# Latent projection: rotary rows copied into the first group's tiles by the engines instead of DMA, and the second batch's rotation finished later on VectorE and GpSimd

A Trainium2 kernel in raw Bass, reviewed for correctness before it was run.

## The reference

~~~python
import numpy as np
import jax
import jax.numpy as jnp
def _softmax(x, axis=-1):
    return jax.nn.softmax(x, axis=axis)
def _gelu(x):
    return jax.nn.gelu(x, approximate=True)
def _silu(x):
    return jax.nn.silu(x)
def _sigmoid(x):
    return jax.nn.sigmoid(x)
def _layernorm(x, axis=-1, eps=1e-05):
    m = jnp.mean(x, axis=axis, keepdims=True)
    v = jnp.var(x, axis=axis, keepdims=True)
    return (x - m) / jnp.sqrt(v + eps)
def _scatter_add(tgt, idx, src, axis=0):
    return tgt.at[idx].add(src)
def _segment_sum(src, seg, n):
    return jax.ops.segment_sum(src, seg, n)
kernel_name = 'mk_hybrid_d1_jaxref_r8_95f911'
def setup_inputs(seed: int=0):
    np.random.seed(seed)
    _w = jnp.asarray
    def _L0_attn_a_setup():
        import jax, jax.numpy as jnp
        import numpy as np
        import math
        D_MODEL, D_C, D_R, NH = (128, 128, 32, 16)
        HD = D_MODEL // NH
        B, T = (2, 256)
        def _rope_tables(T, d_R):
            inv_freq = 1.0 / 10000.0 ** (jnp.arange(0, d_R, 2, dtype=jnp.float32) / d_R)
            t = jnp.arange(T, dtype=jnp.float32)
            freqs = jnp.outer(t, inv_freq)
            return (jnp.cos(freqs), jnp.sin(freqs))
        def _rotary_apply(x, cos, sin):
            d = x.shape[-1]
            x1, x2 = (x[..., :d // 2], x[..., d // 2:])
            return jnp.concatenate([x1 * cos - x2 * sin, x2 * cos + x1 * sin], axis=-1)
        key = jax.random.key(seed)
        ks = jax.random.split(key, 8)
        s = lambda fan_in: 1.0 / math.sqrt(fan_in)
        return {'x': jax.random.normal(ks[0], (B, T, D_MODEL), jnp.float32), 'W_kv_down': jax.random.normal(ks[1], (D_MODEL, D_C), jnp.float32) * s(D_MODEL), 'W_k_up': jax.random.normal(ks[2], (D_C, D_MODEL), jnp.float32) * s(D_C), 'W_v_up': jax.random.normal(ks[3], (D_C, D_MODEL), jnp.float32) * s(D_C), 'W_q': jax.random.normal(ks[4], (D_MODEL, D_MODEL), jnp.float32) * s(D_MODEL), 'W_q_rope': jax.random.normal(ks[5], (D_MODEL, D_R), jnp.float32) * s(D_MODEL), 'W_k_rope': jax.random.normal(ks[6], (D_C, D_R), jnp.float32) * s(D_C), 'W_o': jax.random.normal(ks[7], (D_MODEL, D_MODEL), jnp.float32) * s(D_MODEL)}
    _L0_attn_a_in = _L0_attn_a_setup()
    def _L0_attn_b_setup():
        import jax, jax.numpy as jnp
        import numpy as np
        NUM_HEADS = 16
        USE_MASKING = True
        NEG_INF = -1000000000.0
        key = jax.random.key(seed)
        k1, k2 = jax.random.split(key)
        B, S, D = (2, 256, 128)
        x = jax.random.normal(k1, (B, S, D), dtype=jnp.float32)
        qkv_weights = jax.random.normal(k2, (D, 3 * D), dtype=jnp.float32) * (1.0 / np.sqrt(D))
        return {'x': x, 'qkv_weights': qkv_weights}
    _L0_attn_b_in = _L0_attn_b_setup()
    def _L0_ffn_setup():
        import jax, jax.numpy as jnp
        import numpy as np
        DIM = 128
        NUM_EXPERTS = 8
        HIDDEN = 512
        CAP_FACTOR = 2.0
        B, S = (4, 256)
        key = jax.random.key(seed)
        ks = jax.random.split(key, 6)
        scale_r = 1.0 / np.sqrt(DIM)
        scale_1 = 1.0 / np.sqrt(DIM)
        scale_2 = 1.0 / np.sqrt(HIDDEN)
        return {'x': jax.random.normal(ks[0], (B, S, DIM), dtype=jnp.float32), 'router_w': jax.random.uniform(ks[1], (NUM_EXPERTS, DIM), jnp.float32, -scale_r, scale_r), 'w1': jax.random.uniform(ks[2], (NUM_EXPERTS, DIM, HIDDEN), jnp.float32, -scale_1, scale_1), 'b1': jax.random.uniform(ks[3], (NUM_EXPERTS, HIDDEN), jnp.float32, -scale_1, scale_1), 'w2': jax.random.uniform(ks[4], (NUM_EXPERTS, HIDDEN, DIM), jnp.float32, -scale_2, scale_2), 'b2': jax.random.uniform(ks[5], (NUM_EXPERTS, DIM), jnp.float32, -scale_2, scale_2)}
    _L0_ffn_in = _L0_ffn_setup()
    _d = {'L0_attn_a_x': _L0_attn_a_in['x'], 'L0_attn_a_W_kv_down': _L0_attn_a_in['W_kv_down'], 'L0_attn_a_W_k_up': _L0_attn_a_in['W_k_up'], 'L0_attn_a_W_v_up': _L0_attn_a_in['W_v_up'], 'L0_attn_a_W_q': _L0_attn_a_in['W_q'], 'L0_attn_a_W_q_rope': _L0_attn_a_in['W_q_rope'], 'L0_attn_a_W_k_rope': _L0_attn_a_in['W_k_rope'], 'L0_attn_a_W_o': _L0_attn_a_in['W_o'], 'L0_attn_b_qkv_weights': _L0_attn_b_in['qkv_weights'], 'L0_ffn_router_w': _L0_ffn_in['router_w'], 'L0_ffn_w1': _L0_ffn_in['w1'], 'L0_ffn_b1': _L0_ffn_in['b1'], 'L0_ffn_w2': _L0_ffn_in['w2'], 'L0_ffn_b2': _L0_ffn_in['b2']}
    _x0 = _d['L0_attn_a_x']
    _d['L0_attn_a_x'] = jax.random.normal(jax.random.fold_in(jax.random.key(seed), 1), (2, 1024, 128), dtype=_x0.dtype)
    del _x0
    return _d
def reference(L0_attn_a_x, L0_attn_a_W_kv_down, L0_attn_a_W_k_up, L0_attn_a_W_v_up, L0_attn_a_W_q, L0_attn_a_W_q_rope, L0_attn_a_W_k_rope, L0_attn_a_W_o, L0_attn_b_qkv_weights, L0_ffn_router_w, L0_ffn_w1, L0_ffn_b1, L0_ffn_w2, L0_ffn_b2):
    def _L0_attn_a_ref(x, W_kv_down, W_k_up, W_v_up, W_q, W_q_rope, W_k_rope, W_o):
        import jax, jax.numpy as jnp
        import numpy as np
        import math
        D_MODEL, D_C, D_R, NH = (128, 128, 32, 16)
        HD = D_MODEL // NH
        B, T = (2, 256)
        def _rope_tables(T, d_R):
            inv_freq = 1.0 / 10000.0 ** (jnp.arange(0, d_R, 2, dtype=jnp.float32) / d_R)
            t = jnp.arange(T, dtype=jnp.float32)
            freqs = jnp.outer(t, inv_freq)
            return (jnp.cos(freqs), jnp.sin(freqs))
        def _rotary_apply(x, cos, sin):
            d = x.shape[-1]
            x1, x2 = (x[..., :d // 2], x[..., d // 2:])
            return jnp.concatenate([x1 * cos - x2 * sin, x2 * cos + x1 * sin], axis=-1)
        Bb, Tt, _ = x.shape
        cos, sin = _rope_tables(Tt, D_R)
        cos = cos[None]
        sin = sin[None]
        c_kv = x @ W_kv_down
        k_rope = _rotary_apply(c_kv @ W_k_rope, cos, sin)
        k = (c_kv @ W_k_up).reshape(Bb, Tt, NH, HD)
        v = (c_kv @ W_v_up).reshape(Bb, Tt, NH, HD)
        q = (x @ W_q).reshape(Bb, Tt, NH, HD)
        q_rope = _rotary_apply(x @ W_q_rope, cos, sin)
        scale = math.sqrt(HD + D_R)
        scores = jnp.einsum('bqhd,bkhd->bhqk', q, k)
        scores = scores + jnp.einsum('bqr,bkr->bqk', q_rope, k_rope)[:, None]
        scores = scores / scale
        causal = jnp.triu(jnp.ones((Tt, Tt), dtype=bool), k=1)
        scores = jnp.where(causal[None, None], -jnp.inf, scores)
        w = jax.nn.softmax(scores, axis=-1)
        attn = jnp.einsum('bhqk,bkhd->bqhd', w, v).reshape(Bb, Tt, D_MODEL)
        return attn @ W_o
    def _L0_attn_b_ref(x, qkv_weights):
        import jax, jax.numpy as jnp
        import numpy as np
        NUM_HEADS = 16
        USE_MASKING = True
        NEG_INF = -1000000000.0
        B, S, D = x.shape
        H = NUM_HEADS
        Dh = D // H
        qkv = jnp.einsum('bsd,de->bse', x, qkv_weights)
        qkv = qkv.reshape(-1, 3 * D)
        pre_q = qkv[:, 0 * D:1 * D].reshape(-1, S, H, Dh)
        pre_k = qkv[:, 1 * D:2 * D].reshape(-1, S, H, Dh)
        pre_v = qkv[:, 2 * D:3 * D].reshape(-1, S, H, Dh)
        q = jnp.transpose(pre_q, (0, 2, 1, 3)).reshape(-1, S, Dh)
        v = jnp.transpose(pre_v, (0, 2, 1, 3)).reshape(-1, S, Dh)
        k = jnp.transpose(pre_k, (0, 2, 3, 1)).reshape(-1, S, Dh)
        scale = jnp.asarray(np.sqrt(Dh), dtype=x.dtype)
        a = jnp.einsum('aib,ajb->aij', q, k) / scale
        if USE_MASKING:
            tril = jnp.tril(jnp.ones((S, S), dtype=x.dtype))[None]
            a = tril * a + NEG_INF * (1.0 - tril)
        a = jax.nn.softmax(a, axis=-1)
        heads = jnp.einsum('aij,ajb->aib', a, v)
        heads = heads.reshape(-1, H, S, Dh)
        heads = jnp.transpose(heads, (0, 2, 1, 3)).reshape(-1, S, D)
        return heads
    def _L0_ffn_ref(x, router_w, w1, b1, w2, b2):
        import jax, jax.numpy as jnp
        import numpy as np
        DIM = 128
        NUM_EXPERTS = 8
        HIDDEN = 512
        CAP_FACTOR = 2.0
        B, S = (4, 256)
        Bz, Sz, Dz = x.shape
        E = router_w.shape[0]
        capacity = max(1, int(Sz * CAP_FACTOR / E) + 1)
        scores = jax.nn.softmax(jnp.einsum('bsd,ed->bse', x, router_w), axis=-1)
        scores_t = jnp.swapaxes(scores, 1, 2)
        gate_vals, sel_idx = jax.lax.top_k(scores_t, capacity)
        b_idx = jnp.arange(Bz)[:, None, None]
        tokens = x[b_idx, sel_idx]
        h = jnp.einsum('becd,edh->bech', tokens, w1) + b1[None, :, None, :]
        h = jax.nn.gelu(h, approximate=False)
        y = jnp.einsum('bech,ehd->becd', h, w2) + b2[None, :, None, :]
        gated = y * gate_vals[..., None]
        out = jnp.zeros_like(x).at[b_idx, sel_idx].add(gated)
        return out
    x = L0_attn_a_x
    x = x + _L0_attn_a_ref(_layernorm(x, axis=-1), L0_attn_a_W_kv_down, L0_attn_a_W_k_up, L0_attn_a_W_v_up, L0_attn_a_W_q, L0_attn_a_W_q_rope, L0_attn_a_W_k_rope, L0_attn_a_W_o)
    x = x + _L0_ffn_ref(_layernorm(x, axis=-1), L0_ffn_router_w, L0_ffn_w1, L0_ffn_b1, L0_ffn_w2, L0_ffn_b2)
    x = x + _L0_attn_b_ref(_layernorm(x, axis=-1), L0_attn_b_qkv_weights)
    x = x + _L0_ffn_ref(_layernorm(x, axis=-1), L0_ffn_router_w, L0_ffn_w1, L0_ffn_b1, L0_ffn_w2, L0_ffn_b2)
    return x
_drawn_inputs = setup_inputs
def setup_inputs(seed=0):
    import zlib
    import numpy as np
    out = dict(_drawn_inputs(seed))
    spreads = {}
    factors = {'L0_ffn_b1': 4.541, 'L0_ffn_b2': 3.28}
    for name, (base, spread) in spreads.items():
        noise = np.random.default_rng([zlib.crc32(name.encode()), seed]).standard_normal(out[name].shape)
        drawn = base * np.exp(spread * noise) if base else spread * noise
        out[name] = jnp.asarray(drawn.astype(out[name].dtype))
    for name, factor in factors.items():
        out[name] = (out[name] * factor).astype(out[name].dtype)
    return out
~~~

## The kernel before

This version passed the check below.

Parts that the change does not touch are left out, as marked.

~~~python
from contextlib import ExitStack
import concourse.bass as bass
import numpy as np
from concourse import mybir
ALU = mybir.AluOpType
ACT = mybir.ActivationFunctionType
AX = mybir.AxisListType
F32 = mybir.dt.float32
BF16 = mybir.dt.bfloat16
F16 = mybir.dt.float16
U32 = mybir.dt.uint32
I32 = mybir.dt.int32
F32R = mybir.dt.float32r
P = 128
B, T, D = 2, 1024, 128
NT = B * T // P
NH, HD, DR = 16, 8, 32
CH = 512
NCH = B * T // CH
TPC = CH // P
NE, HID = 8, 512
HB = HID // P
CAPACITY = max(1, int(T * 2.0 / NE) + 1)
EPS = 1e-5
GUESS = float(0x5F3759DF)
GH = 4
NG = NH // GH
GROUPS = B * NG
VW = 32
QSLOT, KSLOT = (0, 0, 1), (0, 1, 0)
NBUF = 3
WAYS, STRIP = 4, 64
KB, MB = len(QSLOT) * HD, STRIP - 1
R2 = len(QSLOT) * DR
M0 = R2 + len(QSLOT) * HD
NEG = -1.0e30
QT = T // P
SETS = [[(0,), (1, 3), (2,)], [(0,), (1,), (2,), (3,), (4,), (5, 7), (6,)]]
HALVES = [(0, 0), (0, 1)] + [(n, c) for n in range(1, GROUPS) for c in (1, 0)]
NU = [len(SETS[c]) * GH for n, c in HALVES]
UNIT0 = [sum(NU[:i]) for i in range(len(NU) + 1)]
SET0 = [sum(len(SETS[c]) for n, c in HALVES[:i]) for i in range(len(HALVES) + 1)]
LAST = {n: max(i for i, half in enumerate(HALVES) if half[0] == n) for n in range(GROUPS)}
FIRST = {n: min(i for i, half in enumerate(HALVES) if half[0] == n) for n in range(GROUPS)}
NST, NPT = 3, 4
# ... lines 46 to 72 left out
PIECES = [pieces_early(), pieces_late()]
TURN = [(j, len(PIECES[c])) for j, (n, c) in enumerate(HALVES)]
LEAD = 17000
TURN_AFTER = 2
EARLY = 5
FIRST_BESIDE = 1
COPY_O, TURN_O = {"a": 5, "b": 9}, {"a": 8, "b": 11}
BURST = {"a": [[(-2, -1), (0,), ()], [(-2, -1), (0,), (), (1, 2), (), (3, 4), ()]],
         "b": [[(-2,), (-1,), (0,)], [(-2,), (-1,), (0,), (1,), (2,), (3,), (4,)]]}
FIRST_BURST = [(), (), (0, 1)]
# ... lines 83 to 106 left out
BESIDE = beside_table()
BITS = range(29, -1, -1)
SLOTS = 2 * P
EDGE = SLOTS
FIRST_SPLIT = 4
FAR = 65536.0
COLS = SLOTS + 2
META = 6
NRING = 4
WORK = B * NE
TILES = (2, 0, 1, 3, 4, 5, 6, 7)
HELD = {t: slice(P if t == QT - 1 else 0, P if t == 0 else SLOTS if t == 1 else COLS) for t in TILES}
PROJECT = {(len(HALVES) - 2, 12): 0, (len(HALVES) - 2, 18): 1}
COPIED = {(i, v + 3): c for (i, v), c in PROJECT.items()}
PROJECTED = {(i, v + 4): c for (i, v), c in PROJECT.items()}
# ... lines 122 to 135 left out
RINGS = {kind: ring_table(kind) for kind in "ab"}
# ... lines 137 to 155 left out
def constants(nc, ctx, m, a):
    sem = lambda name: ctx.enter_context(nc.semaphore(name))
    made, counted = sem("c_made"), sem("c_counted")
    with ExitStack() as local:
        sb = lambda name, shape, dt: local.enter_context(nc.sbuf_tensor(name, shape, dt))
        slot_i = sb("slot_i", [P, COLS], I32)
        tile_i, place_i = sb("tile_i", [P, NT], I32), sb("place_i", [P, NT], I32)
        def load_rope(eng, i, src):
            swapped = m.w_rope[:, i, 1, :].rearrange("p (s r) -> p s r", s=2)
            eng.dma_start(m.w_rope[:, i, 0, :], src).then_inc(m.weights_in, 16)
            eng.dma_start(swapped[:, 0, :], src[:, DR // 2:DR]).then_inc(m.weights_in, 16)
            eng.dma_start(swapped[:, 1, :], src[:, 0:DR // 2]).then_inc(m.weights_in, 16)
        with nc.Block() as block:
            @block.sync
# ... lines 170 to 236 left out
def chunk_norm_vector(dve, m, s, c):
    for t in chunk_tiles(c):
        dve.tensor_scalar(m.xn[:, t, :], m.x[:, t, :], m.mv[:, t, 0:1], m.sc[:, 2, t:t + 1],
                          ALU.subtract, ALU.mult).then_inc(s.xn_by_vector, 1)
def chunk_join(dve, m, s, c):
    rows = slice(c * TPC, (c + 1) * TPC)
# ... lines 243 to 264 left out
IDLE = {"project": {"a": 0, "b": 0}, "attend": {"a": 12, "b": 10}, "piece": 2, "search": 4, "end": 60, "turn": [(0, 0, 10, 0), (4, 4, 22, 0)],
        "logits": [(8, 6, 3, 3), (4, 4, 3, 3)]}
def keep_busy(pe, m, to, count):
    for _ in range(count):
        pe.matmul(to.rearrange("p (a w) -> p a w", a=2), m.ident_b[:, :], m.mask_s[:, :, :], start=True, stop=True,
                  skip_group_check=True)
def load_group(eng, m, kind, n, loaded, sides="kq"):
    if kind == "b":
        for side, t in ((side, {"k": m.k2, "q": m.q2}[side][n % WAYS]) for side in sides):
# ... lines 274 to 288 left out
def project_stage(nc, ctx, m, a, kind, sb, loaded):
    k = f"p{kind}"
    sem = lambda name: ctx.enter_context(nc.semaphore(f"{k}_{name}"))
    latent = kind == "a"
    s = NormSemaphores(sem, [0]) if latent else m.next_norm
    turned, xt_ready = sem("turned"), sem("xt_ready")
    mm, copied, split = sem("mm"), sem("copied"), sem("split")
    chain, first, ones_set = sem("chain"), sem("first"), sem("ones_set")
    stored_q, stored_k = ([sem(f"stored_{side}{b}") for b in range(B)] for side in "qk")
    if latent:
        rope_in, tab_in = [sem(f"rope_in_{side}") for side in "qk"], sem("tab_in")
        fuse_mm, fused = sem("fuse_mm"), sem("fused")
    per = 3 if latent else 2
    xn_ps, one_ps, q_ps, k_ps, v_ps = m.banks[:, 0:2, :], m.banks[:, 2, :], m.banks[:, 3, :], m.banks[:, 4, :], m.banks[:, 5, :]
    q_hl, k_hl = m.q_hl, m.k_hl
    wq = sb("wq", [P, D], F32)
    if latent:
        rw, b2, b1 = m.ot[0:NE, 2 * P:3 * P], m.ot[32:32 + NE, 2 * P:3 * P], m.ot[0:NE * HB, 3 * P:4 * P]
        wk, wv, wr, w_kv_t = (sb(f"w{n}", [P, D], F32) for n in ("k", "v", "r", "kv_t"))
        r_ps = [m.banks[:, 6 + i, :] for i in range(2)]
        rot_all, tab_all = sb("rot", [P, 2, CH], F32), sb("tab", [P, T], F32)
        turns, rot, tab = rot_all[:, 0, :], rot_all[0:2 * DR, 1, :], tab_all[:, :]
        r_hl = m.q2[2][0:2 * DR, :, :].rearrange("p (i b) t -> p i (b t)", i=2)
    n_mm = 4 if latent else 3
    parts = len(KSLOT)
    stores_q = [len(QSLOT) * (NG - 1), len(QSLOT) * (NG + 1)]
    stored_r = sem("stored_r") if latent else None
    stores_k = [parts * (NG - 1), parts * (NG + 1)]
    as_rows = lambda w: w.rearrange("p (g d h) -> p g d h", g=NG, h=GH)
    by_row = lambda w: w.rearrange("p (g h d) -> p g d h", g=NG, h=GH)
    def k_dst(c, part):
        if latent:
            return k_hl[:, part, c * CH:(c + 1) * CH]
        b, s0, n = c * CH // T, (c * CH % T) // HD, CH // HD
        return k_hl[:, part, b * T:(b + 1) * T].rearrange("p (b s) -> p b s", b=HD)[:, :, s0:s0 + n]
    def k_src():
        return k_ps if latent else k_ps.rearrange("p (s b) -> p b s", b=HD)
    def vector(dve):
# ... lines 327 to 338 left out
        for c in range(NCH):
            tok = slice(c * CH, (c + 1) * CH)
            dve.wait_ge(first, 2 * c + 1)
            dve.tensor_tensor(q_hl[:, 1, tok], q_ps, q_hl[:, 0, tok].bitcast(F32), ALU.subtract
                              ).then_inc(split, 1)
            dve.wait_ge(first, 2 * c + 2)
            dve.tensor_tensor(k_dst(c, 1), k_src(), k_dst(c, 0).bitcast(F32), ALU.subtract).then_inc(split, 1)
            if latent:
                dve.wait_ge(mm, n_mm * c + 3)
                if c == 0:
                    dve.wait_ge(tab_in, 16)
                pos = slice(c * CH % T, c * CH % T + CH)
                link(dve.tensor_tensor(turns, r_ps[c % 2], tab[:, pos], ALU.mult))
                link(dve.tensor_tensor(rot, turns[0:2 * DR, :], turns[2 * DR:, :], ALU.add))
                link(dve.tensor_copy(r_hl[:, 0, tok], rot))
                dve.tensor_tensor(r_hl[:, 1, tok], rot, r_hl[:, 0, tok].bitcast(F32), ALU.subtract
                                  ).then_inc(split, 1)
                if c == 1:
                    dve.wait_ge(m.late_in, 96)
                    dve.tensor_copy(m.peers[:, :, :], m.ot[:, 0:2 * P].rearrange("p (k n) -> p k n", k=2))
                    dve.wait_ge(m.rows_turned, 3)
                    dve.tensor_copy(m.rw_t[:, :], one_ps[:, 0:NE])
                    dve.tensor_copy(m.b2_t[:, :], one_ps[:, P:P + NE])
                    dve.tensor_copy(m.b1_t[:, :], one_ps[:, 2 * P:2 * P + NE * HB]).then_inc(m.rows_turned, 1)
    def rope_rows(eng, i, to, slots):
        for s, part in enumerate(slots):
            eng.dma_start(to[DR * s:DR * (s + 1), 0, :].bitcast(F32),
                          r_hl[DR * i:DR * (i + 1), part, 0:T].bitcast(F32)).then_inc(rope_in[i], 16)
    def scalar(act):
        if latent:
            act.dma_start(tab, a["rope"].rearrange("k p t -> (k p) t")).then_inc(tab_in, 16)
            act.wait_ge(fuse_mm, 1)
            act.activation(w_kv_t[:, :], one_ps[:, 0:P], ACT.Copy).then_inc(fused, 1)
            act.wait_ge(m.weights_in, 160)
            for sw in range(2):
                act.activation(wr[:, 2 * sw * DR:(2 * sw + 1) * DR], m.w_rope[:, 0, sw, :], ACT.Copy).then_inc(fused, 1)
            act.wait_ge(fuse_mm, 2)
            act.activation(as_rows(wk[:, :]), by_row(one_ps[:, P:2 * P]), ACT.Copy).then_inc(fused, 1)
            act.activation(wv[:, :], one_ps[:, 2 * P:3 * P], ACT.Copy).then_inc(fused, 1)
            for sw in range(2):
                act.activation(wr[:, (2 * sw + 1) * DR:(2 * sw + 2) * DR], one_ps[:, 3 * P + sw * DR:3 * P + (sw + 1) * DR],
                               ACT.Copy).then_inc(fused, 1)
        def take(c):
            act.wait_ge(turned, c + 1)
            act.activation(m.xt[:, c * CH:(c + 1) * CH], xn_ps[:, c % 2, :], ACT.Copy).then_inc(xt_ready, 1)
        take(0)
        if latent:
            chunk_norm(act, m, s, 1, 2)
        for c in range(NCH):
            tok = slice(c * CH, (c + 1) * CH)
            base = n_mm * c
            act.wait_ge(mm, base + 1)
            act.activation(q_hl[:, 0, tok], q_ps, ACT.Copy).then_inc(first, 1)
            act.wait_ge(mm, base + 2)
            act.activation(k_dst(c, 0), k_src(), ACT.Copy).then_inc(first, 1)
            if c + 2 < NCH:
                chunk_norm(act, m, s, c + 2, 4)
            if c + 1 < NCH:
                take(c + 1)
            if latent and c == 2:
                act.wait_ge(split, 2 * per)
                rope_rows(act, 1, m.k2[0], KSLOT)
            act.wait_ge(mm, n_mm * (c + 1))
            act.activation(m.v[:, c * TPC:(c + 1) * TPC, :],
                           v_ps.rearrange("p (t n) -> p t n", t=TPC), ACT.Copy).then_inc(copied, 1)
    def tensor(pe):
        def turn(c):
            for i in range(TPC):
                s.wait_xn(pe, c * TPC + i)
                if c >= 2 and i == 0:
                    pe.wait_ge(xt_ready, c - 1)
                last = pe.transpose(xn_ps[:, c % 2, i * P:(i + 1) * P], m.xn[:, c * TPC + i, :], m.ident[:, :])
            last.then_inc(turned, 1)
        if latent:
            pe.wait_ge(m.weights_in, 160)
            pe.transpose(one_ps[:, 0:P], m.w_kv[:, :], m.ident[:, :]).then_inc(fuse_mm, 1)
            pe.wait_ge(fused, 1)
            for at, w in ((1, m.w_k), (2, m.w_v)):
                pe.matmul(one_ps[:, at * P:(at + 1) * P], w_kv_t[:, :], w[:, :], start=True, stop=True)
            pe.matmul(one_ps[:, 3 * P:3 * P + 2 * DR], w_kv_t[:, :], m.w_rope[:, 1, :, :].rearrange("p s r -> p (s r)"),
                      start=True, stop=True).then_inc(fuse_mm, 1)
        keep_busy(pe, m, one_ps[:, 0:2 * P], IDLE["project"][kind])
        turn(0)
        for c in range(NCH):
# ... lines 423 to 425 left out
            if c:
                pe.wait_ge(split, per * (c - 1) + 1)
            if c == 0:
                pe.wait_ge(ones_set if latent else chain, 1)
# ... lines 430 to 435 left out
            if c:
                pe.wait_ge(split, per * (c - 1) + 2)
            pe.matmul(k_ps, wk[:, :] if latent else m.w_qkv[:, D:2 * D], xt, start=True, stop=True).then_inc(mm, 1)
            if latent:
                if c >= 2:
                    pe.wait_ge(split, per * (c - 1))
                pe.matmul(r_ps[c % 2], wr[:, :], xt, start=True, stop=True).then_inc(mm, 1)
            if c:
                pe.wait_ge(copied, c)
# ... lines 445 to 457 left out
    def gpsimd(pool):
# ... lines 459 to 462 left out
        else:
# ... lines 464 to 467 left out
            for q, k in zip(m.q2, m.k2):
                link(pool.memset(q[:, :, :].bitcast(F32), 0.0))
                link(pool.memset(k[:, :, :].bitcast(F32), 1.0))
    def store_q(sp, b, groups, done):
        for g in groups:
            for s, part in enumerate(QSLOT):
# ... lines 474 to 476 left out
    def store_k(sp, b, groups, done):
        for g in groups:
            rows = k_hl[g * GH * HD:(g + 1) * GH * HD, :, b * T:(b + 1) * T].bitcast(F32)
            for s, part in enumerate(KSLOT):
                to = m.scratch["k"][b * NG + g, s, :, :]
                if latent:
                    sp.dma_start(to.rearrange("d (h t) -> (d h) t", h=GH), rows[:, part, :]).then_inc(done, 16)
                else:
                    sp.dma_start(to.rearrange("b (p s) -> p b s", p=GH * HD),
                                 rows[:, part, :].rearrange("p (b s) -> p b s", b=HD)).then_inc(done, 16)
    def store_r(sp, b, done):
        if latent:
            for s in range(len(QSLOT)):
                for i, part in enumerate((QSLOT[s], KSLOT[s])):
                    sp.dma_start(m.scratch["r"][b, i, s, :, :],
                                 r_hl[DR * i:DR * (i + 1), part, b * T:(b + 1) * T].bitcast(F32)).then_inc(done, 16)
    def sync(sp):
        if latent:
            for i, t in enumerate(m.k2):
                sp.dma_start(t[M0:M0 + 1, :, :].rearrange("o h (q t) -> o (h q) t", t=P).bitcast(F32), m.ones[0:GH * QT, :]
                             ).then_inc(loaded[i], 16)
            sp.dma_start(m.ot[:, 0:2 * P].rearrange("p (k n) -> p k n", k=2), a["peers"].rearrange("k p n -> p k n")).then_inc(m.late_in, 16)
            sp.dma_start(rw, a["router_w"]).then_inc(m.late_in, 16)
            sp.dma_start(b1, a["b1"].rearrange("e (j p) -> (e j) p", p=P)).then_inc(m.late_in, 16)
            sp.dma_start(b2, a["b2"]).then_inc(m.late_in, 16)
        sp.wait_ge(split, per + 1)
        store_q(sp, 0, [0], stored_q[1])
        sp.wait_ge(split, per + 2)
        store_k(sp, 0, [0], stored_k[1])
        if latent:
            sp.wait_ge(split, 2 * per)
            rope_rows(sp, 0, m.q2[0], QSLOT)
        else:
            sp.wait_ge(ones_set, 2)
        sp.wait_ge(stored_q[1], 16 * len(QSLOT))
        load_group(sp, m, kind, 0, loaded, "q")
        sp.wait_ge(stored_k[1], 16 * len(KSLOT))
        load_group(sp, m, kind, 0, loaded, "k")
        store_q(sp, 0, range(1, NG), stored_q[0])
        if latent:
            sp.wait_ge(split, per * NCH)
            store_r(sp, 1, stored_r)
            store_q(sp, 1, range(NG // 2), stored_q[1])
    def first_keys(act):
        store_k(act, 0, range(1, NG), stored_k[0])
        if latent:
            store_q(act, 1, range(NG // 2, NG), stored_q[1])
    def second_group(sp):
        sp.wait_ge(stored_q[0], 16 * stores_q[0])
        sp.wait_ge(stored_k[0], 16 * stores_k[0])
        if not latent:
            sp.wait_ge(ones_set, 2 * WAYS)
        load_group(sp, m, kind, 1, loaded)
    def second_batch(sp):
        if not latent:
            sp.wait_ge(split, per * NCH)
            store_q(sp, 1, range(NG), stored_q[1])
        store_k(sp, 1, range(NG), stored_k[1])
    stage = Stage()
    stage.vector, stage.scalar, stage.tensor, stage.gpsimd, stage.sync = vector, scalar, tensor, gpsimd, sync
    stage.stored_q, stage.stores_q, stage.stored_k, stage.stores_k = stored_q, stores_q, stored_k, stores_k
    if latent:
        stage.rope_in, stage.stored_r = rope_in, stored_r
    stage.copied, stage.split, stage.splits = copied, split, per * NCH
    stage.first_keys, stage.second_group, stage.second_batch = first_keys, second_group, second_batch
    return stage
def attention_stage(nc, ctx, m, a, kind, sb, loaded, before, norm):
    k = f"t{kind}"
    latent = kind == "a"
    sem = lambda name: ctx.enter_context(nc.semaphore(f"{k}_{name}"))
    scale = float(1.0 / np.sqrt(HD + DR)) if latent else float(1.0 / np.sqrt(HD))
    NH2 = len(HALVES)
    RING = RINGS[kind]
    m_in = [sem(f"m_in{i}") for i in range(2)]
    v_ready = sem("v_ready")
# ... lines 552 to 579 left out
    def head_rows(t, n, h, columns, with_max):
# ... lines 581 to 583 left out
        return t[n % WAYS][at:at + MB + with_max, h // 2, columns]
    def m_rows(eng, j, heads=range(GH)):
        n, c = HALVES[j]
        eng.wait_ge(ring_done, RING[TURN[j]] + 1)
        for h in heads:
            columns = slice(c * CH, (c + 1) * CH)
            at = h % 2 * STRIP + MB
            row = q2[n % NBUF][M0:M0 + 1, h, columns] if latent else q2[n % WAYS][at:at + 1, h // 2, columns]
            eng.dma_start(row.rearrange("o (q t) -> o q t", t=P).bitcast(F32),
                          mt[j % 2][TPC * h:TPC * (h + 1), :].bitcast(F32)).then_inc(m_in[j % 2], 16)
    def load_matrix(eng, e):
        if e:
            eng.wait_ge(w_low, e)
        eng.dma_start(m.w_raw[:, :], a["w1"][e, :, :]).then_inc(w_raw_in, 16)
    def store_matrix(eng, e):
        eng.wait_ge(w_low, e + 1)
        for part in range(2):
            eng.dma_start(m.scratch["w1"][part, e, :, :], m.w_hl[part][:, :].bitcast(F32)).then_inc(m.w1_stored, 16)
    def clear_sums(eng, pieces):
        for piece in pieces:
            (k, half), r = divmod(piece // 8, 2), piece % 8
            eng.dma_start(m.scratch["sum", k, half].rearrange("(p r) d -> p r d", p=P)[:, 2 * r:2 * r + 2, :],
                          m.zero.rearrange("p (o d) -> p o d", o=1).to_broadcast([P, 2, D])).then_inc(m.sums_clear, 16)
    def sync(sp):
# ... lines 608 to 613 left out
        for i, (n, c) in enumerate(HALVES):
# ... lines 615 to 622 left out
            if i == 0 and latent:
                sp.wait_ge(before.stored_k[1], 16 * before.stores_k[1])
                load_group(sp, m, kind, 2, loaded)
                sp.wait_ge(before.stored_q[1], 16 * before.stores_q[1])
            if i == 0 and not latent:
                before.second_batch(sp)
                load_group(sp, m, kind, 2, loaded)
                load_group(sp, m, kind, 3, loaded)
                sp.wait_ge(before.stored_q[1], 16 * before.stores_q[1])
                sp.wait_ge(before.stored_k[1], 16 * before.stores_k[1])
            if i == LAST[n] and n + (NBUF if latent else WAYS) < GROUPS:
                sp.wait_ge(st_ready, UNIT0[i + 1])
                if latent and rope_load(n + NBUF):
                    sp.wait_ge(before.stored_r, 16 * 2 * len(QSLOT))
                load_group(sp, m, kind, n + (NBUF if latent else WAYS), loaded)
    def gpsimd(pool):
        def spread_rope(n, side, h):
            all_t = q2 if side == "q" else k2
            source = all_t[(n if rope_load(n) else n // NG * NG) % NBUF]
            pool.tensor_copy(all_t[n % NBUF][0:R2, h, :], source[0:R2, 0, :]).then_inc(rope_set, 1)
        def copy_v(n):
            b, g = n // NG, n % NG
            pool.wait_ge(before.copied, NCH // B * (b + 1))
            if n >= 2:
                pool.wait_ge(pv_done, SET0[LAST[n - 2] + 1])
# ... lines 648 to 653 left out
            block = pt[(SET0[i] + s) % NPT][:, h, :]
            if len(SETS[c][s]) == 2:
                both = block.rearrange("p (a w) -> p a w", a=4)[:, 0:4:3, :]
                pool.affine_select(out=both, in_=both, compare_op=ALU.is_ge, fill=0.0, base=0,
                                   pattern=[[0, 2], [1, P]], channel_multiplier=-1).then_inc(masked, 1)
            else:
                pool.affine_select(out=block[:, 0:P], in_=block[:, 0:P], compare_op=ALU.is_ge, fill=0.0, base=0,
                                   pattern=[[1, P]], channel_multiplier=-1).then_inc(masked, 1)
        def lower_matrix(e):
            pool.wait_ge(w_high, e + 1)
            pool.tensor_tensor(m.w_hl[1][:, :], m.w_raw[:, :], m.w_hl[0][:, :].bitcast(F32), ALU.subtract).then_inc(w_low, 1)
        if latent:
            pool.wait_ge(before.rope_in[1], 16 * len(KSLOT))
            for h in range(2, GH):
                pool.tensor_copy(k2[0][0:R2, h, :], k2[0][0:R2, 0, :]).then_inc(far_rope, 1)
        copy_v(0)
        if latent:
            pool.wait_ge(before.rope_in[0], 16 * len(QSLOT))
            for n in range(1, NBUF):
                if n == 2:
                    pool.wait_ge(before.stored_r, 16 * 2 * len(QSLOT))
                for h in range(GH):
                    spread_rope(n, "k", h)
                    spread_rope(n, "q", h)
                if n == 1:
                    copy_v(1)
        else:
            copy_v(1)
        for i, (n, c) in enumerate(HALVES):
            new = {LAST[g] + 1: g + NBUF for g in range(GROUPS - NBUF)}.get(i, 0) if latent else 0
# ... lines 684 to 704 left out
    def tensor(pe):
# ... lines 706 to 710 left out
        def max_piece(j, x):
            n, c = HALVES[j]
            if x == 0 and j == FIRST[n]:
                pe.wait_ge(loaded[n % (NBUF if latent else WAYS)], 16 * loads_of(kind, n))
                if latent and n == 0:
                    pe.wait_ge(near_rope, 2)
                elif latent and rope_new(n):
                    pe.wait_ge(rope_set, 2 * sum(rope_copies(g) for g in range(n + 1)))
            if latent and (j, x) == (0, 2):
                pe.wait_ge(far_rope, 2 * (GH - 2))
            to = slot((j, x))
            for products, masks in PIECES[c][x][0]:
# ... lines 723 to 752 left out
        def project_turn(c):
            pe.wait_ge(ring_done, RING["o", LAST[NG - 1]] + 1)
            to = slot(("p", c))
            for i, t in enumerate(chunk_tiles(c)):
# ... lines 757 to 793 left out
        def pieces(u):
            for j, x in BESIDE[u]:
# ... lines 796 to 799 left out
                if u < 0:
                    keep_busy(pe, m, st[0][:, 0:2 * P], IDLE["piece"])
        pe.wait_ge(before.split, before.splits)
        pe.wait_ge(before.copied, NCH)
        keep_busy(pe, m, st[0][:, 0:2 * P], IDLE["attend"][kind])
        pieces(-1)
# ... lines 806 to 825 left out
    def scalar(act):
        def copy_o(i):
            act.wait_ge(pv_done, SET0[i + 1])
            if i:
                act.wait_ge(ring_ready, RING["o", i - 1] + 1)
            act.activation(ot[:, :], o_ps, ACT.Copy).then_inc(o_copied, 1)
        def round_matrix(e):
            act.wait_ge(w_raw_in, 16 * (e + 1))
            if e:
                act.wait_ge(m.w1_stored, 32 * e)
            act.activation(m.w_hl[0][:, :], m.w_raw[:, :], ACT.Copy).then_inc(w_high, 1)
        if latent:
            act.wait_ge(before.rope_in[0], 16 * len(QSLOT))
            for h in range(1, GH):
                act.activation(q2[0][0:R2, h, :], q2[0][0:R2, 0, :].bitcast(F32), ACT.Copy
                               ).then_inc(near_rope if h == 1 else far_rope, 1)
        if latent:
            act.wait_ge(before.split, before.splits)
        before.first_keys(act)
        m_rows(act, 0, range(1, GH, 2))
        for b in range(B if latent else 0):
            act.wait_ge(before.stored_q[b], 16 * before.stores_q[b])
        for i, (n, half) in enumerate(HALVES):
            for v in range(NU[i]):
                s, h = divmod(v, GH)
                u, at, cols = UNIT0[i] + v, SET0[i] + s, set_tiles(half, s)[1]
                act.wait_ge(st_ready, u + 1)
                if h == 0 and at >= NPT:
                    act.wait_ge(pv_done, at - NPT + 1)
                if latent and h == 0 and at == NPT // 2:
                    for b in range(B):
                        act.wait_ge(before.stored_k[b], 16 * before.stores_k[b])
                act.activation(pt[at % NPT][:, h, 0:cols], st[u % NST][:, 0:cols], ACT.Exp,
                               scale=scale).then_inc(exp_done, 1)
# ... lines 860 to 863 left out
                if latent and (i, v) in COPIED:
                    c = COPIED[i, v]
                    act.wait_ge(p_turned, c + 1)
                    act.activation(m.xt[:, c * CH:(c + 1) * CH], mx[RING["p", c] % 2][:, 0, :], ACT.Copy).then_inc(p_copied, 1)
        copy_o(NH2 - 1)
    def vector(dve):
# ... lines 870 to 893 left out
        def normalise(i):
# ... lines 895 to 903 left out
            dve.tensor_tensor(dst.rearrange("p t (h d) -> p t h d", h=GH), turned[:, :, :, 0:HD], each,
                              ALU.mult).then_inc(ring_done, 1)
        def pieces(u):
            for j, x in BESIDE[u]:
# ... lines 908 to 913 left out
        def project_join(c):
            at, rows = RING["p", c], slice(c * TPC, (c + 1) * TPC)
            x = m.x[:, rows, :].rearrange("p t n -> p (t n)")
            dve.wait_ge(ring_ready, at + 1)
            dve.tensor_tensor(x, x, mx[at % 2][:, 1, :], ALU.add).then_inc(ring_done, 1)
            dve.wait_ge(ring_done, at + 1)
            chunk_measure(dve, m, norm, c)
            if c == 1:
                chunk_scale(dve, m, norm, 0, 2)
                dve.wait_ge(norm.scaled, 2)
                for done in range(2):
                    chunk_norm_vector(dve, m, norm, done)
        if latent:
            dve.wait_ge(before.rope_in[1], 16 * len(KSLOT))
            dve.tensor_copy(k2[0][0:R2, 1, :], k2[0][0:R2, 0, :]).then_inc(near_rope, 1)
        pieces(-1)
        for i in range(NH2):
            if i == NH2 - 1 and not latent:
                dve.wait_ge(ring_done, RING["o", LAST[NG - 1]] + 1)
                for c in range(NCH // B):
                    chunk_join(dve, m, norm, c)
                    chunk_measure(dve, m, norm, c)
                chunk_scale(dve, m, norm, 0, NCH // B)
                dve.wait_ge(norm.scaled, NCH // B)
                for c in range(NCH // B):
                    chunk_norm_vector(dve, m, norm, c)
            for v in range(NU[i]):
# ... lines 941 to 953 left out
def project_and_attend(nc, ctx, m, a, kind, norm):
    loaded = [ctx.enter_context(nc.semaphore(f"loaded_{kind}{i}")) for i in range(NBUF if kind == "a" else WAYS)]
    with ExitStack() as local:
        sb = lambda name, shape, dt: local.enter_context(nc.sbuf_tensor(f"{kind}_{name}", shape, dt))
# ... lines 958 to 963 left out
        m.banks = local.enter_context(nc.psum_tensor(f"{kind}_banks", [P, 8, CH], F32))
# ... lines 965 to 987 left out
def feed_forward_stage(nc, ctx, m, a, k, sb, banks, out, norm):
    def sem(name):
        if name not in m.signals:
            m.signals[name] = ctx.enter_context(nc.semaphore(f"f_{name}"))
# ... lines 992 to 1066 left out
    stored = sem("stored") if last_layer else None
    def store_out(eng, c):
        eng.wait_ge(finished, c + 1)
        eng.dma_start(out.rearrange("b (t p) d -> p (b t) d", p=P)[:, c * TPC:(c + 1) * TPC, :],
                      m.x[:, c * TPC:(c + 1) * TPC, :]).then_inc(stored, 16)
    def gpsimd(pool):
# ... lines 1073 to 1085 left out
        def scatter(q):
            b, e = divmod(q, NE)
            to = e % 2
            if e >= 2:
                pool.wait_ge(scattered[b][to], scatters(e // 2))
            for half in range(2):
                pool.wait_ge(gated, 2 * q + half + 1)
                pool.indirect_dma_start(sums_out[to], at(index[:, q, half:half + 1]), yg[q % NRING][:, half, :], None,
                                        compute_op=ALU.add).then_inc(scattered[b][to], 16)
        for c in range(NCH):
            lower(c)
# ... lines 1097 to 1256 left out
    def scalar(act):
        def take_x(c):
            act.wait_ge(turned, place[c] + 1)
            act.activation(m.xt[:, chunk(c)], xn_ps[c], ACT.Copy).then_inc(x_taken, 1)
        def split_x(c):
            if c in norm.by_vector:
                act.wait_ge(norm.xn_by_vector, (norm.by_vector.index(c) + 1) * TPC)
            else:
                act.wait_ge(norm.xn_by_act, (norm.by_act.index(c) + 1) * TPC)
            act.activation(x_hl[:, 0, span(c), :], m.xn[:, span(c), :], ACT.Copy).then_inc(x_high, 1)
        def x_copy(q):
            for part in range(2):
                act.wait_ge(x_picked, 2 * q + part + 1)
                act.activation(xg[q % 2][:, part, :], x_ps[part], ACT.Copy).then_inc(x_ready, 1)
        def gelu(q):
            e = q % NE
# ... lines 1273 to 1287 left out
        if projected:
            for c in (2, 3):
                act.wait_ge(attn_turned, c - 1)
                act.activation(m.xt[:, chunk(c)], a_ps[:, c % 2, :], ACT.Copy).then_inc(attn_copied, 1)
            take_x(0)
            take_x(1)
# ... lines 1294 to 1319 left out
    def vector(dve):
# ... lines 1321 to 1341 left out
        link(dve.tensor_reduce(peak[:, :], l, AX.X, ALU.max))
        dve.tensor_tensor(e_x[:, :, :], l, each(peak[:, :]), ALU.subtract).then_inc(scored, 1)
        dve.wait_ge(exp_done, 1)
        link(dve.tensor_reduce(total[:, :], e_x[:, :, :], AX.X, ALU.add))
        link(dve.reciprocal(total[:, :], total[:, :]))
        dve.tensor_tensor(score[:, :, :], e_x[:, :, :], each(total[:, :]), ALU.mult).then_inc(scored, 1)
        dve.wait_ge(rows_turned, 1)
        link(dve.tensor_copy(rows[:, :], s_ps))
        limit = trial[:, :].bitcast(F32)
        def count_above():
            dve.tensor_scalar(above[:, :], rows[:, :], limit, 0.0, ALU.is_ge,
                              ALU.add, accum_out=count[:, 0:1]).then_inc(count_ready, 1)
        def count_last():
            link(dve.tensor_scalar(above[:, :], rows[:, :], limit, 0.0, ALU.is_gt, ALU.add, accum_out=count[:, 0:1]))
# ... lines 1356 to 1376 left out
        def spots():
# ... lines 1378 to 1380 left out
            dve.scalar_tensor_tensor(out=spot[:, :], in0=order_in[:, :], scalar=c_ps[:, 2:3], in1=take[:, :],
                                     op0=ALU.add, op1=ALU.mult).then_inc(spotted, 1)
            dve.wait_ge(spot_turned, 1)
            link(dve.tensor_copy(spot_t[:, :], spot_ps))
# ... lines 1385 to 1404 left out
        def gates(q):
# ... lines 1406 to 1410 left out
            for half in range(2):
                dve.tensor_scalar(yg[q % NRING][:, half, :], yt_ps[:, half * P:(half + 1) * P],
                                  found[:, q, half, 1:2], None, ALU.mult).then_inc(gated, 1)
        def edge_masks():
            dve.tensor_scalar(edge_hot[:, :, :].rearrange("p t e -> p (t e)"), spot_t[:, :], float(EDGE + 1), None, ALU.is_equal
# ... lines 1416 to 1424 left out
        def edge_scale(b):
            dve.wait_ge(edge_back, b + 1)
            dve.tensor_scalar(edge_y[:, b, :], edge_y_ps[b], edge_gate[:, b:b + 1], None, ALU.mult).then_inc(edge_gated, 1)
        def edge_add(c):
            dve.wait_ge(edge_mm, c + 1)
# ... lines 1430 to 1488 left out
def feed_forward(nc, ctx, m, a, k, out, norm):
    with ExitStack() as local:
        sb = lambda name, shape, dt=F32: local.enter_context(nc.sbuf_tensor(f"f{k}_{name}", shape, dt))
        banks = local.enter_context(nc.psum_tensor(f"f{k}_banks", [P, 8, CH], F32))
# ... lines 1493 to 1509 left out
def block_kernel(nc, a, out):
    with ExitStack() as ctx:
        sb = lambda name, shape, dt=F32: ctx.enter_context(nc.sbuf_tensor(name, shape, dt))
# ... lines 1513 to 1535 left out
        m.weights_in, m.late_in = ctx.enter_context(nc.semaphore("weights_in")), ctx.enter_context(nc.semaphore("late_in"))
        m.x_in = [ctx.enter_context(nc.semaphore(f"x_in{c}")) for c in range(NCH // 2)]
        m.rows_turned = ctx.enter_context(nc.semaphore("rows_turned"))
        m.scratch = {n: nc.dram_tensor(f"scratch_{n}", (GROUPS, len(QSLOT), HD, GH * T), F32).ap()
                     for n in "qk"}
        m.scratch["r"] = nc.dram_tensor("scratch_r", (B, 2, len(QSLOT), DR, T), F32).ap()
        for k in range(2):
            m.scratch["place", k] = nc.dram_tensor(f"scratch_place{k}", (NT, NE, P), F32).ap()
            for half in range(2):
                m.scratch["sum", k, half] = nc.dram_tensor(f"scratch_sum{k}{half}", (B * T, D), F32).ap()
# ... lines 1546 to 1549 left out
        m.scattered = [[ctx.enter_context(nc.semaphore(f"f_scattered{b}{half}")) for half in range(2)] for b in range(B)]
        m.sums_clear = ctx.enter_context(nc.semaphore("sums_clear"))
        m.w1_stored = ctx.enter_context(nc.semaphore("w1_stored"))
        m.scratch["w1"] = nc.dram_tensor("scratch_w1", (2, NE, P, HID), F32).ap()
        m.matrix_in = [ctx.enter_context(nc.semaphore(f"matrix_in{e}")) for e in range(NE)]
        constants(nc, ctx, m, a)
        m.next_norm = NormSemaphores(lambda name: ctx.enter_context(nc.semaphore(f"pb_{name}")), [0])
        for k, kind in enumerate("ab"):
            norm = NormSemaphores(lambda name: ctx.enter_context(nc.semaphore(f"f{k}_{name}")), [0, 1, 3] if k == 0 else [0, 1, 2])
# ... lines 1559 to 1571 left out
_INS = {"x": "L0_attn_a_x", "W_kv_down": "L0_attn_a_W_kv_down", "W_k_up": "L0_attn_a_W_k_up",
# ... lines 1573 to 1575 left out
def kernel(**inputs):
# ... lines 1577 to 1581 left out
    for short, array in {**given, **tables()}.items():
        arrays[f"in_{short}"] = array
        args[short] = nc.dram_tensor(f"in_{short}", array.shape, mybir.dt.from_np(array.dtype),
                                              kind="ExternalInput").ap()
    out = nc.dram_tensor("out_0", (B, T, D), F32, kind="ExternalOutput").ap()
# ... lines 1587 to 1590 left out
~~~

## The change

The first attention group should get its rotary rows sooner. Instead of two sets of SBUF-to-SBUF DMAs issued after chunk 1, VectorE and ScalarE copy each chunk's rows into `k2[0]` and `q2[0]` after that chunk is split. For the second batch, VectorE only multiplies by the table inside the chunk loop, which frees the PSUM bank. The half-sum follows the loop, and GpSimd does the high/low split in `low_turns` before the rows are stored to scratch.

~~~diff
--- before.py
+++ after.py
@@ -307,8 +307,11 @@
         wk, wv, wr, w_kv_t = (sb(f"w{n}", [P, D], F32) for n in ("k", "v", "r", "kv_t"))
         r_ps = [m.banks[:, 6 + i, :] for i in range(2)]
         rot_all, tab_all = sb("rot", [P, 2, CH], F32), sb("tab", [P, T], F32)
         turns, rot, tab = rot_all[:, 0, :], rot_all[0:2 * DR, 1, :], tab_all[:, :]
+        turns_of = [turns, turns, turns, m.w_raw[:, :]]
+        rot_of = [rot, rot, rot, m.w_hl[0][0:2 * DR, :].bitcast(F32)]
+        summed, rolled = sem("summed"), sem("rolled")
         r_hl = m.q2[2][0:2 * DR, :, :].rearrange("p (i b) t -> p i (b t)", i=2)
     n_mm = 4 if latent else 3
     parts = len(KSLOT)
     stores_q = [len(QSLOT) * (NG - 1), len(QSLOT) * (NG + 1)]
@@ -347,24 +350,41 @@
                 dve.wait_ge(mm, n_mm * c + 3)
                 if c == 0:
                     dve.wait_ge(tab_in, 16)
                 pos = slice(c * CH % T, c * CH % T + CH)
-                link(dve.tensor_tensor(turns, r_ps[c % 2], tab[:, pos], ALU.mult))
-                link(dve.tensor_tensor(rot, turns[0:2 * DR, :], turns[2 * DR:, :], ALU.add))
-                link(dve.tensor_copy(r_hl[:, 0, tok], rot))
-                dve.tensor_tensor(r_hl[:, 1, tok], rot, r_hl[:, 0, tok].bitcast(F32), ALU.subtract
-                                  ).then_inc(split, 1)
+                turned_r = dve.tensor_tensor(turns_of[c], r_ps[c % 2], tab[:, pos], ALU.mult)
+                if c >= 2:
+                    turned_r.then_inc(split, 1)
+                else:
+                    link(turned_r)
+                    link(dve.tensor_tensor(rot, turns[0:2 * DR, :], turns[2 * DR:, :], ALU.add))
+                    link(dve.tensor_copy(r_hl[:, 0, tok], rot))
+                    dve.tensor_tensor(r_hl[:, 1, tok], rot, r_hl[:, 0, tok].bitcast(F32), ALU.subtract
+                                      ).then_inc(split, 1)
+                    dve.wait_ge(split, per * (c + 1))
+                    rope_slots(dve.tensor_copy, 1, m.k2[0], KSLOT, c)
                 if c == 1:
                     dve.wait_ge(m.late_in, 96)
                     dve.tensor_copy(m.peers[:, :, :], m.ot[:, 0:2 * P].rearrange("p (k n) -> p k n", k=2))
                     dve.wait_ge(m.rows_turned, 3)
                     dve.tensor_copy(m.rw_t[:, :], one_ps[:, 0:NE])
                     dve.tensor_copy(m.b2_t[:, :], one_ps[:, P:P + NE])
                     dve.tensor_copy(m.b1_t[:, :], one_ps[:, 2 * P:2 * P + NE * HB]).then_inc(m.rows_turned, 1)
-    def rope_rows(eng, i, to, slots):
+        if latent:
+            for c in (2, 3):
+                dve.wait_ge(split, per * (c + 1))
+                dve.tensor_tensor(rot_of[c], turns_of[c][0:2 * DR, :], turns_of[c][2 * DR:, :], ALU.add).then_inc(summed, 1)
+    def rope_slots(copy, i, to, slots, c):
+        tok = slice(c * CH, (c + 1) * CH)
         for s, part in enumerate(slots):
-            eng.dma_start(to[DR * s:DR * (s + 1), 0, :].bitcast(F32),
-                          r_hl[DR * i:DR * (i + 1), part, 0:T].bitcast(F32)).then_inc(rope_in[i], 16)
+            copy(to[DR * s:DR * (s + 1), 0, tok], r_hl[DR * i:DR * (i + 1), part, tok].bitcast(F32)).then_inc(rope_in[i], 1)
+    def low_turns(pool):
+        for c in (2, 3):
+            tok = slice(c * CH, (c + 1) * CH)
+            pool.wait_ge(summed, c - 1)
+            pool.tensor_copy(r_hl[:, 0, tok], rot_of[c]).then_inc(rolled, 1)
+            pool.wait_ge(rolled, 2 * (c - 2) + 1)
+            pool.tensor_tensor(r_hl[:, 1, tok], rot_of[c], r_hl[:, 0, tok].bitcast(F32), ALU.subtract).then_inc(rolled, 1)
     def scalar(act):
         if latent:
             act.dma_start(tab, a["rope"].rearrange("k p t -> (k p) t")).then_inc(tab_in, 16)
             act.wait_ge(fuse_mm, 1)
@@ -396,12 +416,15 @@
             if c + 1 < NCH:
                 take(c + 1)
             if latent and c == 2:
                 act.wait_ge(split, 2 * per)
-                rope_rows(act, 1, m.k2[0], KSLOT)
+                rope_slots(lambda to, of: act.activation(to, of, ACT.Copy), 0, m.q2[0], QSLOT, 1)
             act.wait_ge(mm, n_mm * (c + 1))
             act.activation(m.v[:, c * TPC:(c + 1) * TPC, :],
                            v_ps.rearrange("p (t n) -> p t n", t=TPC), ACT.Copy).then_inc(copied, 1)
+            if latent and c == 1:
+                act.wait_ge(split, per)
+                rope_slots(lambda to, of: act.activation(to, of, ACT.Copy), 0, m.q2[0], QSLOT, 0)
     def tensor(pe):
         def turn(c):
             for i in range(TPC):
                 s.wait_xn(pe, c * TPC + i)
@@ -502,22 +525,20 @@
         sp.wait_ge(split, per + 1)
         store_q(sp, 0, [0], stored_q[1])
         sp.wait_ge(split, per + 2)
         store_k(sp, 0, [0], stored_k[1])
-        if latent:
-            sp.wait_ge(split, 2 * per)
-            rope_rows(sp, 0, m.q2[0], QSLOT)
-        else:
+        if not latent:
             sp.wait_ge(ones_set, 2)
         sp.wait_ge(stored_q[1], 16 * len(QSLOT))
         load_group(sp, m, kind, 0, loaded, "q")
         sp.wait_ge(stored_k[1], 16 * len(KSLOT))
         load_group(sp, m, kind, 0, loaded, "k")
         store_q(sp, 0, range(1, NG), stored_q[0])
         if latent:
             sp.wait_ge(split, per * NCH)
+            store_q(sp, 1, range(NG // 2), stored_q[1])
+            sp.wait_ge(rolled, 4)
             store_r(sp, 1, stored_r)
-            store_q(sp, 1, range(NG // 2), stored_q[1])
     def first_keys(act):
         store_k(act, 0, range(1, NG), stored_k[0])
         if latent:
             store_q(act, 1, range(NG // 2, NG), stored_q[1])
@@ -535,9 +556,9 @@
     stage = Stage()
     stage.vector, stage.scalar, stage.tensor, stage.gpsimd, stage.sync = vector, scalar, tensor, gpsimd, sync
     stage.stored_q, stage.stores_q, stage.stored_k, stage.stores_k = stored_q, stores_q, stored_k, stores_k
     if latent:
-        stage.rope_in, stage.stored_r = rope_in, stored_r
+        stage.rope_in, stage.stored_r, stage.low_turns = rope_in, stored_r, low_turns
     stage.copied, stage.split, stage.splits = copied, split, per * NCH
     stage.first_keys, stage.second_group, stage.second_batch = first_keys, second_group, second_batch
     return stage
 def attention_stage(nc, ctx, m, a, kind, sb, loaded, before, norm):
@@ -662,14 +683,17 @@
         def lower_matrix(e):
             pool.wait_ge(w_high, e + 1)
             pool.tensor_tensor(m.w_hl[1][:, :], m.w_raw[:, :], m.w_hl[0][:, :].bitcast(F32), ALU.subtract).then_inc(w_low, 1)
         if latent:
-            pool.wait_ge(before.rope_in[1], 16 * len(KSLOT))
+            pool.wait_ge(before.rope_in[1], 2 * len(KSLOT))
+            pool.tensor_copy(k2[0][0:R2, 1, :], k2[0][0:R2, 0, :]).then_inc(near_rope, 1)
+            pool.wait_ge(before.rope_in[0], 2 * len(QSLOT))
+            pool.tensor_copy(q2[0][0:R2, 1, :], q2[0][0:R2, 0, :]).then_inc(near_rope, 1)
             for h in range(2, GH):
                 pool.tensor_copy(k2[0][0:R2, h, :], k2[0][0:R2, 0, :]).then_inc(far_rope, 1)
+            before.low_turns(pool)
         copy_v(0)
         if latent:
-            pool.wait_ge(before.rope_in[0], 16 * len(QSLOT))
             for n in range(1, NBUF):
                 if n == 2:
                     pool.wait_ge(before.stored_r, 16 * 2 * len(QSLOT))
                 for h in range(GH):
@@ -834,12 +858,11 @@
             if e:
                 act.wait_ge(m.w1_stored, 32 * e)
             act.activation(m.w_hl[0][:, :], m.w_raw[:, :], ACT.Copy).then_inc(w_high, 1)
         if latent:
-            act.wait_ge(before.rope_in[0], 16 * len(QSLOT))
-            for h in range(1, GH):
-                act.activation(q2[0][0:R2, h, :], q2[0][0:R2, 0, :].bitcast(F32), ACT.Copy
-                               ).then_inc(near_rope if h == 1 else far_rope, 1)
+            act.wait_ge(before.rope_in[0], 2 * len(QSLOT))
+            for h in range(2, GH):
+                act.activation(q2[0][0:R2, h, :], q2[0][0:R2, 0, :].bitcast(F32), ACT.Copy).then_inc(far_rope, 1)
         if latent:
             act.wait_ge(before.split, before.splits)
         before.first_keys(act)
         m_rows(act, 0, range(1, GH, 2))
@@ -922,11 +945,8 @@
                 chunk_scale(dve, m, norm, 0, 2)
                 dve.wait_ge(norm.scaled, 2)
                 for done in range(2):
                     chunk_norm_vector(dve, m, norm, done)
-        if latent:
-            dve.wait_ge(before.rope_in[1], 16 * len(KSLOT))
-            dve.tensor_copy(k2[0][0:R2, 1, :], k2[0][0:R2, 0, :]).then_inc(near_rope, 1)
         pieces(-1)
         for i in range(NH2):
             if i == NH2 - 1 and not latent:
                 dve.wait_ge(ring_done, RING["o", LAST[NG - 1]] + 1)
~~~

## The check

The check is the build for the chip, then a run in the instruction-level simulator with its race detector on. The run must end, and the outputs must be finite and agree with the reference within bounds. The ways it can end:

A. it passes
B. a data race: two accesses to the same memory (SBUF, PSUM or DRAM) that nothing orders, a PSUM bank conflict among them
C. a semaphore race: a wait that different increments can meet, or an increment or clear that is not ordered with a wait and can change what the wait sees
D. deadlock or hang: instructions wait on each other for ever, whether the build finds the cycle, the simulator stops, or the run times out
E. NaN or inf turns up in an output or on the way
F. wrong values: finite, but they differ from the reference by more than the check allows
G. a read of memory that was never written or still holds another tile's data, or an access out of bounds
H. the build refuses the kernel: no space, an operand or instruction that the hardware rules do not allow, or a check of the builder such as low-precision accumulation
I. the chip stops the program with an error

## The review, before the run

**Scratch borrowed for chunk 3 (least trust).** `turns_of[3]` is `m.w_raw` and `rot_of[3]` is `m.w_hl[0][0:2 * DR, :]`.
- Shapes fit: `w_raw` receives `w1[e]`, 128 x 512, which equals [P, CH].
- The next writer of `w_raw` is `load_matrix(eng, 0)`, which has no wait for e = 0, and its call site is not shown.
- If it is on the sync queue, it is ordered. The projection's `sync` ends with `sp.wait_ge(rolled, 4)`, GpSimd reaches 4 only after `summed` is 2, and `summed` follows VectorE's read of `w_raw`.
- `round_matrix` writes `w_hl[0]` only after `w_raw_in`, so it is then also behind `rolled` 4.
- A load issued from ScalarE would lean on a longer chain. `stored_q` no longer helps, because `store_q` now precedes the `rolled` wait.

**Counts on `split`.** Each chunk still adds 3: q, k, and either the low rotary part (c < 2) or `turned_r` (c >= 2). The total is 12 = `per * NCH`. All increments come from VectorE in order, so the waits for 9 and 12 after the loop are exact.

**PSUM.** `turned_r` is the last reader of `r_ps[c % 2]`; it carries the increment for c >= 2, and for c < 2 the later subtract does. TensorE reuses the bank at c = 2 and 3 after `split` 3 and 6. Attention takes the banks after 12. Safe.

**`turns` and `rot`.** Chunk 2 keeps `turns`, and chunk 3 writes elsewhere. The late sum into `rot` follows chunk 1's wait for `split` 6, so the last reader is done. `rot_all` is a local allocation not attached to `m`, so attention does not name it.

**`rope_in`.** Three copies per chunk over two chunks give 6 on each side, and every visible wait is `2 * len(...)` = 6. ScalarE reads `r_hl` after `split` 3 and 6. VectorE waits on its own `split` before `rope_slots`.

**`near_rope` and `far_rope`.** GpSimd now supplies both `near_rope` increments (k and q, head 1), and TensorE waits for 2. `far_rope` gets two from GpSimd and two from ScalarE, and the wait is `2 * (GH - 2)` = 4. Head 0 rows reach TensorE through `rope_in`, then GpSimd, then `near_rope`.

**`summed` and `rolled`.** GpSimd waits for `summed` 1 and 2. `rolled` runs 1 to 4, with waits at 1 and 3 before each subtract. These instructions all use partitions 0:64.

**`r_hl` reuse in `q2[2]`.** GpSimd overwrites it in `spread_rope(2, ...)` only after both `rope_in` waits and `stored_r` 96, which is 6 DMAs. `store_r` follows `rolled` 4.

**Deadlock.** `low_turns` needs only VectorE's post-loop sums and the `rope_in` counts. VectorE and ScalarE do not need that GpSimd work to finish the projection, and sync is the only side blocked on `rolled`. The removed `split` 6 wait was not needed for `store_q`, since `split` 4 already covers both q chunks of batch 0.

**Partitions and dtypes.** Rope copies start at partitions 0, 32 and 64 with 32 rows. The earlier sum already moved partitions 64:128 onto 0:64. Copying already rounded values again changes nothing. GpSimd already writes a rounded low part in `lower_matrix`.

**VectorE quadrant hazard.** The Trainium skill's page "VectorE: DVE Perf Modes" describes a hang after an instruction whose two SBUF inputs start in different quadrants. The two late sums are such instructions and have lost their `link`. By that page's model the second is held by its own second input. What follows the second should be a piece gated on `ring_ready` that reads PSUM, which is not exposed by itself. A small doubt stays.

**Resources.** Two more semaphores are added against the 256 on the core, of which some are reserved. The total cannot be counted from what is shown. No SBUF is added.

Chances: A 80%, B 7%, C 2%, D 3%, E 1%, F 2%, G 1%, H 3%, I 1%.

Forecast: A

## The result

The version failed with a semaphore race.

~~~text
SemaphoreRace: Activation (I-3171) increments semaphore 145:pa_stored_q1 from 144 to 160 and is not ordered after SP (I-136)'s wait for it >= 48, which can be met by SP (I-128) (incremented it to 16), SP (I-129) (incremented it to 32), SP (I-130) (incremented it to 48) and also by SP (I-129) (incremented it to 32), SP (I-130) (incremented it to 48) and this update: on hardware the wait may pass after either.
~~~

## The repair

A later version passed the same check. Against the failing version:

~~~diff
--- before.py
+++ after.py
@@ -535,18 +535,19 @@
         store_q(sp, 0, range(1, NG), stored_q[0])
         if latent:
             sp.wait_ge(split, per * NCH)
             store_q(sp, 1, range(NG // 2), stored_q[1])
             sp.wait_ge(rolled, 4)
             store_r(sp, 1, stored_r)
     def first_keys(act):
         store_k(act, 0, range(1, NG), stored_k[0])
         if latent:
+            act.wait_ge(loaded[0], 16 * loads_of(kind, 0))
             store_q(act, 1, range(NG // 2, NG), stored_q[1])
     def second_group(sp):
         sp.wait_ge(stored_q[0], 16 * stores_q[0])
         sp.wait_ge(stored_k[0], 16 * stores_k[0])
         if not latent:
             sp.wait_ge(ones_set, 2 * WAYS)
         load_group(sp, m, kind, 1, loaded)
     def second_batch(sp):
         if not latent:
~~~

## Why

**The fault.** `stored_q[1]` is raised by DMAs from two queues, and one of its waits asks for a middle value.

- SP stores group 0 with `store_q(sp, 0, [0], stored_q[1])`. That is one DMA per entry of `QSLOT`, so three, worth 48.
- SP then waits with `sp.wait_ge(stored_q[1], 16 * len(QSLOT))`, which is 48, and loads group 0's q rows back from scratch.
- SP adds six more with `store_q(sp, 1, range(NG // 2), stored_q[1])`. SP issues these after its own wait, so they cannot meet it.
- ScalarE adds six with `store_q(act, 1, range(NG // 2, NG), stored_q[1])` in `first_keys`. The total is fifteen, or 240, which is `16 * stores_q[1]`.

A wait for 48 is sound only if the three SP stores alone can meet it. In the failing version nothing ties ScalarE's stores to SP's three stores or to its wait for 48. Before `first_keys`, ScalarE waits for `rope_in[0]` and for `split` 12. ScalarE's own copies now raise `rope_in[0]`, and VectorE raises `split`. Neither shows that SP's three stores have landed or that its wait has passed.

The tool describes exactly this. The wait can be met by I-128, I-129 and I-130, or by I-129, I-130 and the ScalarE update. In the second case the first store may still be in flight. In the simulated run the named update moved the semaphore from 144 to 160, far above 48. The objection is therefore to the missing order, not to an early pass seen in that run.

**What the change took away.** In the earlier version SP issued `rope_rows(sp, 0, m.q2[0], QSLOT)` after its group 0 stores and before the wait for 48. ScalarE then waited with `act.wait_ge(before.rope_in[0], 16 * len(QSLOT))`. ScalarE's stores thus came after later DMAs of the same SP queue had completed. Replacing those DMAs with ScalarE copies turned a cross-engine wait into a wait on ScalarE itself.

That earlier chain did not pass through SP's wait either. The likely reason it was accepted is that the checker took the completions of those later SP DMAs to imply the earlier group 0 stores on that queue. No message shown states this.

**The repair.** It is one line, placed before ScalarE's q stores: `act.wait_ge(loaded[0], 16 * loads_of(kind, 0))`. TensorE uses the same count for group 0 in `max_piece`. Part of that count comes from `load_group(sp, m, kind, 0, loaded, "q")`, which SP issues only after its wait for 48. When ScalarE passes the new wait, SP's wait has already passed, so ScalarE's increments can no longer meet it.

This cures the fault, because it adds the missing order. `store_k(act, 0, range(1, NG), stored_k[0])` stays ahead of the new wait and is harmless, since only ScalarE's DMAs raise `stored_k[0]`. The repair has no unrelated lines.

The evidence does not settle what the new wait costs in time. A separate semaphore for group 0's q stores should also remove the race (not run).

## On a chip

It could do harm, though probably rarely: SP's wait could pass with some of group 0's q rows not yet in scratch, and `load_group` would then bring stale bytes into `q2[0]` and give wrong scores without an error. The Trainium skill's page "DMA: Bandwidth & Descriptors" reports this effect for two in-flight DMAs sharing one semaphore, where the later one's early increments fill the count. From the code, ScalarE reaches its stores only after `split` 12 while SP's q stores need only `split` 4, so SP or its first stores would have to lag a long way; no chip run is shown.

## The review in hindsight

The review gave C 2% and never counted `stored_q[1]`. Under `rope_in` it wrote: "Three copies per chunk over two chunks give 6 on each side, and every visible wait is `2 * len(...)` = 6." The number is right, but it was not asked whose increments those six now are. In the diff the raiser of `rope_in[0]` moves from SP's DMAs to ScalarE's own copies, so ScalarE's wait no longer says anything about SP's group 0 stores.

The second step is: "The removed `split` 6 wait was not needed for `store_q`, since `split` 4 already covers both q chunks of batch 0." That examines the data `store_q` reads. It does not examine the ordering that the deleted `rope_rows` DMAs gave to ScalarE.

The printed lines were enough. `first_keys` raises `stored_q[1]` from ScalarE, SP waits for 48 on the same semaphore, and the final count is 240. A middle-value wait on a semaphore raised by DMAs from two queues calls for a path to the increments it is not meant to count, from that wait, or at least from the increments meant to meet it, and for ScalarE's increments the failing version has neither.

## What to carry to other kernels

When a change replaces a DMA's completion with an engine's own copy, list what each wait on that semaphore used to imply about the issuing queue, not only whether the new count matches. For every semaphore raised from two queues, find each wait below the final total and show that the increments it is not meant to count come after it, or at least after the increments meant to meet it. If no such path exists, put a wait ahead of those increments, on something that can complete only after the middle wait has passed, as the `loaded[0]` wait does here.
